# Lookup-weight feed-forward, multi-head attention, and a gated block with ternary feed-forward

A Trainium2 kernel in raw Bass, and a series of changes to it. Each change is traced through the code, then its result is given.

The kernel runs three blocks in turn on a residual `acc` kept in SBUF: a gated feed-forward whose weights come from a 16-entry table, a 16-head attention, and a last block with a key-value gate and a ternary-weight feed-forward. Large products are split into rounded upper and lower halves: the scalar engine writes the upper half, gpsimd or the vector engine subtracts to get the lower half, and the tensor engine sums the products in PSUM. In the last block the feed-forward covers four groups of 512 tokens with five hidden slices each, so `n` runs from 0 to 19. Each slice passes from `fc_done` to `relu_done`, `h_done`, `hh_done` and `hl_done`, and `outputs(g)` raises `y_done` by two per group. The halves of odd groups go to `hts_hi[1]` and `hts_lo[1]`, allocated from the space that `kv` and `w_raw` have released, and only semaphore waits keep the two uses apart.

## The inputs

The reference program's inputs, by name, type and shape:

~~~text
L0_attn_resid_pre: float32 [2, 1024, 256]
L0_attn_W_Q: float32 [16, 256, 128]
L0_attn_W_K: float32 [16, 256, 128]
L0_attn_W_V: float32 [16, 256, 128]
L0_attn_W_O: float32 [16, 128, 256]
L0_attn_b_Q: float32 [16, 128]
L0_attn_b_K: float32 [16, 128]
L0_attn_b_V: float32 [16, 128]
L0_attn_b_O: float32 [256]
L0_ffn_lut: float32 [16]
L0_ffn_gate_idx: int32 [688, 256]
L0_ffn_up_idx: int32 [688, 256]
L0_ffn_down_idx: int32 [256, 688]
L1_attn_W_in: float32 [256, 768]
L1_attn_b_in: float32 [768]
L1_attn_W_out: float32 [256, 256]
L1_attn_b_out: float32 [256]
L1_attn_gamma: float32 [256]
L1_attn_beta: float32 [256]
L1_ffn_w_fc: float32 [640, 256]
L1_ffn_w_proj: float32 [256, 640]
~~~

## The kernel

This version passes the check below. Parts that the changes do not touch are left out, as marked.

~~~python
from contextlib import ExitStack
import concourse.bass as bass
from concourse import mybir
F32 = mybir.dt.float32
F32R = mybir.dt.float32r
I32 = mybir.dt.int32
ALU = mybir.AluOpType
ACT = mybir.ActivationFunctionType
AX = mybir.AxisListType
P = 128
B, S, D = 2, 1024, 256
T = B * S // P
KT = D // P
H, DH = 16, 128
CH = 512
EPS = 1e-5
SCALE = float(DH) ** -0.5
INTER = 688
IT = 6
ISIZE = [115] * 4 + [114] * 2
IOFF = [sum(ISIZE[:i]) for i in range(IT)]
LUT = 16
HID = 640
HT = HID // P
class Unit:
# ... lines 26 to 28 left out
    def __add__(self, d):
        return Unit(self.h, self.o + d)
    def exists(self):
        return not isinstance(self.h, int) or 0 <= 2 * self.h + self.o < 2 * H
# ... lines 33 to 36 left out
    def has_head(self, d=0):
        return not isinstance(self.h, int) or 0 <= self.head(d) < H
def wait(eng, sem, value):
    if not isinstance(value, int) or value > 0:
        eng.wait_ge(sem, value)
def split_products(pe, out, parts, **flags):
    n = len(parts)
    for i, (whi, wlo, xhi, xlo) in enumerate(parts):
        pe.matmul(out, whi, xhi, start=(i == 0), stop=False, **flags)
        pe.matmul(out, whi, xlo, start=False, stop=False, **flags)
        last = pe.matmul(out, wlo, xhi, start=False, stop=(i == n - 1), **flags)
    return last
def front_block(nc, x, idx, lut, b_o, ident_d, acc, xt_hi, xt_lo, ident):
    G = 4
    TG = T // G
    WG = KT * INTER
    WCOLS = 2 * WG + IT * D
    with ExitStack() as ctx:
        def sb(name, shape, dt=F32):
            return ctx.enter_context(nc.sbuf_tensor(name, shape, dt))
        def pb(name, shape):
            return ctx.enter_context(nc.psum_tensor(name, shape, F32))
        def sem(name):
            return ctx.enter_context(nc.semaphore(name))
# ... lines 61 to 87 left out
        stats_done = sem("f_stats_done")
        var_done = sem("f_var_done")
        std_done = sem("f_std_done")
        rstd_done = sem("f_rstd_done")
        xn_done = sem("f_xn_done")
        xt_tr = sem("f_xt_tr")
        xt_hi_done = sem("f_xt_hi_done")
        xt_lo_done = sem("f_xt_lo_done")
        bo_done = sem("f_bo_done")
        dlut_done = sem("f_dlut_done")
        bits_done = sem("f_bits_done")
        cand_done = sem("f_cand_done")
        sel_done = sem("f_sel_done")
        whi_done = sem("f_whi_done")
        wlo_done = sem("f_wlo_done")
        gate_done = sem("f_gate_done")
        up_done = sem("f_up_done")
        silu_done = sem("f_silu_done")
        h_done = sem("f_h_done")
        hhi_done = sem("f_hhi_done")
        hlo_done = sem("f_hlo_done")
        down_step = sem("f_down_step")
        acc_done = sem("f_acc_done")
        PIECES = [(o + i * n, n) for o, n in ((0, WG // 4), (WG, WG // 4), (2 * WG, IT * D // 4))
                  for i in range(4)]
# ... lines 113 to 116 left out
        def _(sp):
            sp.dma_start(lut_sb[:, :], lut[0, :].partition_broadcast(P)).then_inc(lut_in, 16)
            x_v = x.rearrange("(g t p) d -> g p t d", p=P, t=TG)
            for g in range(G):
                sp.dma_start(acc[:, g * TG:(g + 1) * TG, :], x_v[g]).then_inc(x_in[g], 16)
            sp.dma_start(bo[:, :], b_o[0, :].partition_broadcast(P)).then_inc(bo_in, 16)
        @block.scalar
        def _(act):
            act.dma_start(ident[:, :], ident_d).then_inc(ident_in, 16)
            for i, (a, b) in enumerate(((0, WG), (WG, 2 * WG), (2 * WG, WCOLS))):
                act.dma_start(idx_sb[:, a:b], idx[:, a:b]).then_inc(idx_in[i], 16)
            for g in range(G):
                act.wait_ge(var_done, g + 1)
                act.activation(std[:, g * TG:(g + 1) * TG], veps[:, g * TG:(g + 1) * TG],
                               ACT.Sqrt).then_inc(std_done, 1)
            def xt_upper(n):
                g, kt = n // KT, n % KT
                act.wait_ge(xt_tr, n + 1)
                act.activation(xt_hi[:, kt, g * CH:(g + 1) * CH], gate[n % 2][:, :],
                               ACT.Copy).then_inc(xt_hi_done, 1)
            def candidates(m):
                cols = PIECES[m][1]
                act.wait_ge(bits_done, 4 * m + 1)
                if m >= 2:
                    act.wait_ge(sel_done, 7 * (m - 1))
                if m >= 3:
                    act.wait_ge(whi_done, m - 2)
                    act.wait_ge(wlo_done, m - 2)
                for j in range(LUT // 2):
                    act.activation(candidate(m, j, cols), bit[:, m % 2, 0, 0:cols], ACT.Identity,
                                   bias=lut_sb[:, 2 * j:2 * j + 1],
                                   scale=dlut[:, j:j + 1]).then_inc(cand_done, 1)
            act.wait_ge(dlut_done, 1)
            candidates(0)
            for m, (off, cols) in enumerate(PIECES):
                if m < G:
                    for kt in range(KT):
                        xt_upper(KT * m + kt)
                if m + 1 < len(PIECES):
                    candidates(m + 1)
                act.wait_ge(sel_done, 7 * (m + 1))
                act.activation(w_hi[:, off:off + cols], candidate(m, 0, cols),
                               ACT.Copy).then_inc(whi_done, 1)
            with act.Fori(0, G) as c:
                for i in range(IT):
                    m = ISIZE[i]
                    act.wait_ge(gate_done, c * IT + i + 1)
                    if i >= 2:
                        act.wait_ge(h_done, c * IT + i - 1)
                    act.activation(sg[0:m, i % 2, :], gate[i % 2][0:m, :],
                                   ACT.Silu).then_inc(silu_done, 1)
                    act.wait_ge(h_done, c * IT + i + 1)
                    act.activation(ht_hi[0:m, i, :], h32[0:m, i % 2, :],
                                   ACT.Copy).then_inc(hhi_done, 1)
        @block.gpsimd
        def _(pool):
            pool.wait_ge(bo_in, 16)
            for m, (off, cols) in enumerate(PIECES):
                if m < G:
                    pool.wait_ge(xn_done, m + 1)
                    t = acc[:, m * TG:(m + 1) * TG, :]
                    pool.tensor_tensor(t, t, bo[:, :].unsqueeze(1).to_broadcast([P, TG, D]),
                                       ALU.add).then_inc(bo_done, 1)
                pool.wait_ge(whi_done, m + 1)
                pool.tensor_tensor(w_lo[:, off:off + cols], candidate(m, 0, cols),
                                   w_hi[:, off:off + cols].bitcast(F32), ALU.subtract).then_inc(wlo_done, 1)
            with pool.Fori(0, G) as c:
                for i in range(IT):
                    m = ISIZE[i]
                    pool.wait_ge(hhi_done, c * IT + i + 1)
                    pool.tensor_tensor(ht_lo[0:m, i, :], h32[0:m, i % 2, :],
                                       ht_hi[0:m, i, :].bitcast(F32), ALU.subtract).then_inc(hlo_done, 1)
        @block.vector
        def _(dve):
# ... lines 191 to 201 left out
            dve.tensor_tensor(dlut[:, :], lut_sb[:, :].rearrange("p (j two) -> p j two", two=2)[:, :, 1],
                              lut_sb[:, :].rearrange("p (j two) -> p j two", two=2)[:, :, 0],
                              ALU.subtract).then_inc(dlut_done, 1)
            for g in range(G):
                ts = range(g * TG, (g + 1) * TG)
# ... lines 207 to 227 left out
            for m, (off, cols) in enumerate(PIECES):
                if m + 1 < len(PIECES):
                    bits(m + 1)
                for n in range(KT * m, KT * (m + 1) if m < G else 0):
                    g, kt = n // KT, n % KT
                    dve.wait_ge(xt_hi_done, n + 1)
                    dve.tensor_tensor(xt_lo[:, kt, g * CH:(g + 1) * CH], gate[n % 2][:, :],
                                      xt_hi[:, kt, g * CH:(g + 1) * CH].bitcast(F32),
                                      ALU.subtract).then_inc(xt_lo_done, 1)
                n = 7 * m
                for b, step in ((1, 1), (2, 2), (3, 4)):
# ... lines 239 to 261 left out
        def _(pe):
            pe.wait_ge(ident_in, 16)
            for n in range(G * KT):
                g, kt = n // KT, n % KT
                pe.wait_ge(xn_done, g + 1)
                if n >= 2:
                    pe.wait_ge(xt_lo_done, n - 1)
                for t in range(TG):
                    last = pe.transpose(gate[n % 2][:, t * P:(t + 1) * P],
                                        xn[:, g * TG + t, kt * P:(kt + 1) * P], ident[:, :])
                last.then_inc(xt_tr, 1)
            pe.wait_ge(xt_lo_done, G * KT)
            wg_hi, wu_hi = (w_hi[:, o:o + WG].rearrange("p (k n) -> p k n", k=KT) for o in (0, WG))
            wg_lo, wu_lo = (w_lo[:, o:o + WG].rearrange("p (k n) -> p k n", k=KT) for o in (0, WG))
            wd_hi = w_hi[:, 2 * WG:WCOLS].rearrange("p (k n) -> p k n", k=IT)
            wd_lo = w_lo[:, 2 * WG:WCOLS].rearrange("p (k n) -> p k n", k=IT)
            pe.wait_ge(wlo_done, 8)
            def down_products(c, i):
                m = ISIZE[i]
                pe.wait_ge(hlo_done, c * IT + i + 1)
                for t in range(TG):
                    o = down[:, t, 0:D]
                    hi, lo = ht_hi[0:m, i, t * P:(t + 1) * P], ht_lo[0:m, i, t * P:(t + 1) * P]
                    pe.matmul(o, hi, wd_hi[0:m, i, :], start=(i == 0), stop=False)
                    pe.matmul(o, hi, wd_lo[0:m, i, :], start=False, stop=False)
                    last = pe.matmul(o, lo, wd_hi[0:m, i, :], start=False, stop=(i == IT - 1))
                last.then_inc(down_step, 1)
            with pe.Fori(0, G) as c:
                xs = [(xt_hi[:, kt, bass.ds(c * CH, CH)], xt_lo[:, kt, bass.ds(c * CH, CH)])
                      for kt in range(KT)]
                for i in range(IT):
                    cols = slice(IOFF[i], IOFF[i] + ISIZE[i])
                    if i >= 2:
                        pe.wait_ge(h_done, c * IT + i - 1)
                    split_products(pe, gate[i % 2][0:ISIZE[i], :],
                                   [(wg_hi[:, kt, cols], wg_lo[:, kt, cols], *xs[kt]) for kt in range(KT)]
                                   ).then_inc(gate_done, 1)
                    split_products(pe, up[i % 2][0:ISIZE[i], :],
                                   [(wu_hi[:, kt, cols], wu_lo[:, kt, cols], *xs[kt]) for kt in range(KT)]
                                   ).then_inc(up_done, 1)
                pe.wait_ge(wlo_done, len(PIECES))
                pe.wait_ge(acc_done, c)
                for i in range(IT):
                    down_products(c, i)
def heads_block(nc, w_qkv, w_o, tri_d, cos_d, sin_d, rec_rows, acc, xt_hi, xt_lo, ident):
    QT = S // P
    K0, Q0, K1, Q1, V0, V1 = range(6)
    KMAT, QMAT = 0, 1
    MQKV = KT * DH
    RAW = 3 * MQKV + 3
    LAG = 2
    TJ = [0, 1, 2, 3, 4, 6, 8, 10, 12]
    JOBS = [("proj", 1, K0), ("tr", -1, 8), ("tr", -1, 9),
# ... lines 315 to 321 left out
    with ExitStack() as ctx:
        def sb(name, shape, dt=F32):
            return ctx.enter_context(nc.sbuf_tensor(name, shape, dt))
        def sem(name):
            return ctx.enter_context(nc.semaphore(name))
# ... lines 327 to 354 left out
        scores = [ctx.enter_context(nc.psum_tensor(f"a_scores{i}", [P, S], F32)) for i in range(2)]
        banks = [ctx.enter_context(nc.psum_tensor(f"a_bank{i}", [P, CH], F32)) for i in range(4)]
# ... lines 357 to 424 left out
        def _(sp):
            def load_qkv(n):
                wait(sp, wlo_done, n * 2)
                sp.dma_start(raw[:, :], w_qkv[bass.ds(n, 1), :, :].rearrange("o p c -> p (o c)")
                             ).then_inc(raw_in, 16)
            def load_o(n):
                wait(sp, wolo_done, n)
                sp.dma_start(raw_o[:, :], w_o[bass.ds(n, 1), :, :].rearrange("o p c -> p (o c)")
                             ).then_inc(raw_o_in, 16)
            def spread(u, c):
                sp.wait_ge(rec_done, u.count(2, c + 1))
                sp.dma_start(rec_rows[c, :].rearrange("(t p) -> p t", p=P),
                             rec[:, c, :], allow_slow_non_contiguous=True).then_inc(rec_out, 16)
                sp.wait_ge(rec_out, u.count(32, 16 * c + 16))
                sp.dma_start(rec_bc[:, c, :], rec_rows[c, :].partition_broadcast(P)
                             ).then_inc(rec_in[c], 16)
            def slot(u):
                if (u + -1).exists():
                    spread(u + -1, 1)
                if u.o % 2 and u.has_head(2):
                    load_qkv(u.head(2))
                if not u.exists():
                    return
                if u.o % 2 == 0:
                    load_o(u.head())
                spread(u, 0)
            load_qkv(0)
            sp.dma_start(tri[:, :], tri_d).then_inc(tri_in, 16)
            sp.dma_start(cos[:, :], cos_d).then_inc(tables_in, 16)
            sp.dma_start(sin[:, :], sin_d).then_inc(tables_in, 16)
            slot(Unit(0, -1))
            slot(Unit(0, 0))
            slot(Unit(0, 1))
            with sp.Fori(1, H - 1) as h:
                slot(Unit(h, 0))
                slot(Unit(h, 1))
            slot(Unit(H - 1, 0))
            slot(Unit(H - 1, 1))
            slot(Unit(H, 0))
        @block.scalar
        def _(act):
# ... lines 466 to 477 left out
            def slot(u):
# ... lines 479 to 523 left out
                for j in range(QT):
# ... lines 525 to 541 left out
                    if u.exists() and u.o % 2 and j == 1:
                        act.wait_ge(raw_o_in, u.head() * 16 + 16)
                        if (v_ + -1).exists():
                            act.wait_ge(out_done, (v_ + -1).count(4, 4))
                        act.activation(wo_hi[:, :], raw_o[:, :], ACT.Copy).then_inc(wohi_done, 1)
                    if u.exists() and u.o % 2 == 0 and u.has_head(1):
                        if j == 6:
# ... lines 549 to 563 left out
        def _(pool):
            def weights_lo(a, b, done):
                pool.wait_ge(whi_done, done)
                pool.tensor_tensor(w_lo[:, a:b, :, :],
                                   raw[:, a * MQKV:b * MQKV].rearrange("p (m k n) -> p m k n", m=b - a, k=KT),
                                   w_hi[:, a:b, :, :].bitcast(F32), ALU.subtract).then_inc(wlo_done, 1)
            def slot(u):
                n, v_ = u + 1, u + -1
# ... lines 572 to 583 left out
                def qk_lower(m):
# ... lines 585 to 587 left out
                    pool.tensor_tensor(qk_lo[:, n.batch, mat, r], rot_a[:, m % 2, :],
                                       qk_hi[:, n.batch, mat, r].bitcast(F32),
                                       ALU.subtract).then_inc(qklo_done, 1)
                for j in range(QT):
                    if n.exists() and 3 <= j <= 6:
# ... lines 593 to 601 left out
                    if u.exists() and u.o % 2 and j == 1:
                        pool.wait_ge(wohi_done, u.head() + 1)
                        pool.tensor_tensor(wo_lo[:, :], raw_o[:, :], wo_hi[:, :].bitcast(F32),
                                           ALU.subtract).then_inc(wolo_done, 1)
                    if u.exists() and u.o % 2 == 0 and u.has_head(1):
                        if j == 6:
# ... lines 608 to 623 left out
        def _(dve):
            def slot(u):
# ... lines 626 to 683 left out
                def z_lower(c):
                    dve.wait_ge(zhi_done, v_.count(2, c + 1))
                    r = slice(c * CH, (c + 1) * CH)
                    dve.tensor_tensor(z_lo[:, r], z[:, c, :], z_hi[:, r].bitcast(F32),
                                      ALU.subtract).then_inc(zlo_done, 1)
                def add_out(q):
                    dve.wait_ge(out_done, v_.count(4, q + 1))
# ... lines 691 to 831 left out
def back_block(nc, w_in_d, b_q_d, b_kv_d, w_out_d, b_out_d, gb_d, w_fc_d, w_proj_d, cos_d, sin_d, out,
               acc, xt_hi, xt_lo, ident):
    G = 4
    TG = T // G
    TB = S // P
    R = D // 4
    NW = HID * D
    with ExitStack() as ctx:
        def sb(name, shape, dt=F32):
            return ctx.enter_context(nc.sbuf_tensor(name, shape, dt))
        def pb(name, shape):
            return ctx.enter_context(nc.psum_tensor(name, shape, F32))
        def sem(name):
            return ctx.enter_context(nc.semaphore(name))
# ... lines 846 to 849 left out
        rstd = sb("b_rstd", [P, 2, T])
        xn = sb("b_xn", [P, T, D])
        yt = sb("b_yt", [P, 2, CH])
        yt_hi = sb("b_yt_hi", [P, KT, B * S], F32R)
        yt_lo = sb("b_yt_lo", [P, KT, B * S], F32R)
        w_in = sb("b_w_in", [P, KT * 3 * D])
        w_in_hi = sb("b_w_in_hi", [P, KT, 3 * D], F32R)
        w_in_lo = sb("b_w_in_lo", [P, KT, 3 * D], F32R)
        gb = sb("b_gb", [P, 2 * KT])
        b_q = sb("b_b_q", [P, KT])
        b_kv = sb("b_b_kv", [P, 2 * D])
        b_out = sb("b_b_out", [P, D])
        rot = sb("b_rot", [P, 2, 2, TB, R])
        cos = sb("b_cos", [P, TB, R])
        sin = sb("b_sin", [P, TB, R])
        squares = sb("b_squares", [P, 2, TB])
        norms = sb("b_norms", [P, 2, TB])
        normp = sb("b_normp", [P, TB])
        inv = sb("b_inv", [P, TB])
        a_col = sb("b_a_col", [P, KT])
        w_out = sb("b_w_out", [P, KT, D])
        w_a = sb("b_w_a", [P, KT, D])
        w_a_hi = sb("b_w_a_hi", [P, KT, D], F32R)
        w_a_lo = sb("b_w_a_lo", [P, KT, D], F32R)
        w_ter = sb("b_w_ter", [P, 2, HT * D], F32R)
        wsum = sb("b_wsum", [P, 2])
        wmean = sb("b_wmean", [P, 2])
        thr = sb("b_thr", [P, 2])
        nthr = sb("b_nthr", [P, 2])
        ones = sb("b_ones", [P, P])
        r32 = sb("b_r32", [P, 2, CH])
        h32 = sb("b_h32", [P, 2, CH])
        ht_hi = sb("b_ht_hi", [P, HT, CH], F32R)
        ht_lo = sb("b_ht_lo", [P, HT, CH], F32R)
        with nc.sbuf_tensor("b_kv", [P, TB, 2 * D], F32) as kv, \
                nc.sbuf_tensor("b_w_raw", [P, 2, HT * D], F32) as w_raw:
            pass
        hts_hi = [ht_hi, sb("b_ht_hi1", [P, HT, CH], F32R)]
        hts_lo = [ht_lo, sb("b_ht_lo1", [P, HT, CH], F32R)]
        trb = [pb(f"b_tr{i}", [P, CH]) for i in range(2)]
        kvb = [pb(f"b_kvb{i}", [P, CH]) for i in range(2)]
        qb = [pb(f"b_qb{i}", [P, CH]) for i in range(2)]
        small = pb("b_small", [P, CH])
        sqb = pb("b_sqb", [P, CH])
        w_in_in = sem("b_w_in_in")
        small_in = sem("b_small_in")
        w_raw_in = sem("b_w_raw_in")
        stat = sem("b_stat")
        var_done = sem("b_var_done")
        std_done = sem("b_std_done")
        rstd_done = sem("b_rstd_done")
# ... lines 901 to 943 left out
        def rotate(eng, m, done, b):
            re, im = (kvs[b][:, :, m * D + i * R:m * D + (i + 1) * R] for i in (0, 1))
            base = 6 * b
            wait(eng, done, base)
            eng.tensor_tensor(rot[:, m, 0, :, :], re, cos[:, :, :], ALU.mult).then_inc(done, 1)
            eng.tensor_tensor(rot[:, m, 1, :, :], im, sin[:, :, :], ALU.mult).then_inc(done, 1)
            eng.wait_ge(done, base + 1)
            eng.tensor_tensor(re, re, sin[:, :, :], ALU.mult).then_inc(done, 1)
            eng.wait_ge(done, base + 2)
            eng.tensor_tensor(im, im, cos[:, :, :], ALU.mult).then_inc(done, 1)
            eng.wait_ge(done, base + 4)
            eng.tensor_tensor(im, im, re, ALU.add).then_inc(done, 1)
            eng.wait_ge(done, base + 5)
            eng.tensor_tensor(re, rot[:, m, 0, :, :], rot[:, m, 1, :, :], ALU.subtract).then_inc(done, 1)
        @block.sync
        def _(sp):
            sp.dma_start(w_raw[:, 0, :], w_fc_d).then_inc(w_raw_in, 16)
            sp.dma_start(w_raw[:, 1, :], w_proj_d).then_inc(w_raw_in, 16)
            sp.dma_start(w_in[:, :], w_in_d).then_inc(w_in_in, 16)
            sp.dma_start(gb[:, :], gb_d).then_inc(small_in, 16)
            sp.dma_start(b_q[:, :], b_q_d).then_inc(small_in, 16)
            sp.dma_start(b_kv[:, :], b_kv_d[0, :].partition_broadcast(P)).then_inc(small_in, 16)
            sp.dma_start(b_out[:, :], b_out_d[0, :].partition_broadcast(P)).then_inc(small_in, 16)
            sp.dma_start(cos[:, :, :], cos_d).then_inc(small_in, 16)
            sp.dma_start(sin[:, :, :], sin_d).then_inc(small_in, 16)
            sp.dma_start(w_out[:, :, :], w_out_d).then_inc(small_in, 16)
            for g in range(G):
                sp.wait_ge(out_done, 2 * g + 2)
                sp.dma_start(out_v[g], acc[:, g * TG:(g + 1) * TG, :]).then_inc(stored, 16)
            sp.wait_ge(stored, 16 * G)
        SMALL = 16 * 7
        @block.scalar
        def _(act):
            def roots(which, g):
                act.wait_ge(var_done, G * which + g + 1)
                s = slice(g * TG, (g + 1) * TG)
                act.activation(std[:, which, s], veps[:, which, s], ACT.Sqrt).then_inc(std_done, 1)
            def upper(which, g, kt):
                n = KT * (G * which + g) + kt
                r = slice(g * CH, (g + 1) * CH)
                act.wait_ge(tr_done, n + 1)
                if which == 0:
                    act.activation(xt_hi[:, kt, r], trb[n % 2][:, :], ACT.Copy).then_inc(thi_done, 1)
                    return
                if g:
                    act.wait_ge(tlo_done, n - KT + 1)
                act.activation(yt[:, kt, :], trb[n % 2][:, :], ACT.Identity, bias=gb[:, KT + kt:KT + kt + 1],
                               scale=gb[:, kt:kt + 1]).then_inc(shift_done, 1)
                act.wait_ge(shift_done, KT * g + kt + 1)
                act.activation(yt_hi[:, kt, r], yt[:, kt, :], ACT.Copy).then_inc(thi_done, 1)
            for g in range(G):
                roots(0, g)
            act.wait_ge(w_in_in, 16)
            act.activation(w_in_hi[:, :, :], w_in[:, :].rearrange("p (k n) -> p k n", k=KT),
                           ACT.Copy).then_inc(wih_done, 1)
            for g in range(G):
                for kt in range(KT):
# ... lines 1001 to 1003 left out
            for m in range(2):
                act.activation(ht_hi[:, :, :].rearrange("p a b -> p (a b)")[:, m * HT * D:(m + 1) * HT * D],
                               w_raw[:, m, :], ACT.Abs, accum_out=wsum[:, m:m + 1]).then_inc(wsum_done, 1)
            act.wait_ge(small_in, SMALL)
            for g in range(G):
                for kt in range(KT):
                    upper(1, g, kt)
            def weights_a_hi(b):
                act.wait_ge(wa_done, 2 * (b + 1))
                if b:
                    act.wait_ge(y_done, 4)
                act.activation(w_a_hi[:, :, :], w_a[:, :, :], ACT.Copy).then_inc(wah_done, 1)
            for g in range(G):
                for t in range(g * TG, (g + 1) * TG):
                    act.wait_ge(kv_done, t + 1)
                    for m in range(2):
                        if t or m:
                            act.wait_ge(sq_done, 2 * t + m)
                        act.activation(sqb[:, 0:D], kvs[t // TB][:, t % TB, m * D:(m + 1) * D], ACT.Square,
                                       accum_out=squares[:, m, t % TB:t % TB + 1]).then_inc(sq_done, 1)
                for half in range(KT):
                    n = KT * g + half
# ... lines 1026 to 1032 left out
                    act.activation(yt_hi[:, half, g * CH:(g + 1) * CH], yt[:, half, :],
                                   ACT.Copy).then_inc(qh_done, 1)
                if g % 2:
                    act.wait_ge(sq_done, 2 * (g + 1) * TG)
                    wait(act, inv_done, g // 2)
                    act.activation(norms[:, :, :], squares[:, :, :], ACT.Sqrt).then_inc(norms_done, 1)
                if g == 3:
                    weights_a_hi(0)
            def relu(n):
                act.wait_ge(fc_done, n + 1)
                act.wait_ge(wmean_done, 1)
                if n >= 2:
                    act.wait_ge(h_done, n - 1)
                act.activation(r32[:, n % 2, :], fcb[n % 4][:, :], ACT.Relu,
                               scale=wmean[:, 0:1]).then_inc(relu_done, 1)
            def hidden_upper(n):
                act.wait_ge(h_done, n + 1)
                wait(act, y_done, 2 * (n // HT - 1))
                if n == HT:
                    act.wait_ge(a_done, 1)
                act.activation(hts_hi[n // HT % 2][:, n % HT, :], h32[:, n % 2, :], ACT.Copy).then_inc(hh_done, 1)
            relu(0)
            for n in range(G * HT):
                if n + 1 < G * HT:
                    relu(n + 1)
                if n == 2 * HT + 2:
                    weights_a_hi(1)
                hidden_upper(n)
        @block.gpsimd
        def _(pool):
            pool.memset(ones[:, :], 1.0).then_inc(ones_done, 1)
            pool.wait_ge(wih_done, 1)
            pool.tensor_tensor(w_in_lo[:, :, :], w_in[:, :].rearrange("p (k n) -> p k n", k=KT),
                               w_in_hi[:, :, :].bitcast(F32), ALU.subtract).then_inc(wil_done, 1)
            pool.wait_ge(small_in, SMALL)
            for g in range(G):
                t = acc[:, g * TG:(g + 1) * TG, :]
                pool.wait_ge(norm1, g + 1)
                pool.tensor_tensor(t, t, xn[:, g * TG:(g + 1) * TG, :], ALU.add).then_inc(res_done, 1)
                pool.wait_ge(res_done, 2 * g + 1)
                pool.tensor_tensor(t, t, b_out[:, :].unsqueeze(1).to_broadcast([P, TG, D]),
                                   ALU.add).then_inc(res_done, 1)
            for b in range(B):
                pool.wait_ge(sq_done, 2 * TB * (b + 1))
                rotate(pool, 1, rotv, b)
            def gated_lower(b):
                pool.wait_ge(wah_done, b + 1)
                pool.tensor_tensor(w_a_lo[:, :, :], w_a[:, :, :], w_a_hi[:, :, :].bitcast(F32),
                                   ALU.subtract).then_inc(wal_done, 1)
            gated_lower(0)
            pool.wait_ge(tern, 5)
            for n in range(G * HT):
                if n == 2 * HT + 2:
                    gated_lower(1)
                pool.wait_ge(hh_done, n + 1)
                g = n // HT % 2
                pool.tensor_tensor(hts_lo[g][:, n % HT, :], h32[:, n % 2, :],
                                   hts_hi[g][:, n % HT, :].bitcast(F32), ALU.subtract).then_inc(hl_done, 1)
        @block.vector
        def _(dve):
            def statistics(which, g, src):
                ts = range(g * TG, (g + 1) * TG)
                base = 2 * (G * which + g)
                for t in ts:
                    last = dve.bn_stats(stats[:, which, t, :], src[:, t, :])
                last.then_inc(stat, 1)
                dve.wait_ge(stat, base + 1)
                for t in ts:
                    last = dve.bn_aggr(mv[:, which, t, :], stats[:, which, t, :])
                last.then_inc(stat, 1)
                dve.wait_ge(stat, base + 2)
                s = slice(g * TG, (g + 1) * TG)
                dve.tensor_scalar(veps[:, which, s], mv[:, which, s, 1], EPS, None,
                                  ALU.add).then_inc(var_done, 1)
# ... lines 1107 to 1115 left out
            def lower(which, g, kt):
# ... lines 1117 to 1119 left out
                if which == 0:
                    dve.tensor_tensor(xt_lo[:, kt, r], trb[n % 2][:, :], xt_hi[:, kt, r].bitcast(F32),
                                      ALU.subtract).then_inc(tlo_done, 1)
                else:
                    dve.tensor_tensor(yt_lo[:, kt, r], yt[:, kt, :], yt_hi[:, kt, r].bitcast(F32),
                                      ALU.subtract).then_inc(tlo_done, 1)
            for g in range(G):
                statistics(0, g, acc)
# ... lines 1128 to 1142 left out
            def ternary_weights():
# ... lines 1144 to 1147 left out
                dve.tensor_scalar(thr[:, :], wmean[:, :], 0.7, None, ALU.mult)
                dve.tensor_scalar(nthr[:, :], wmean[:, :], -0.7, None, ALU.mult).then_inc(tern, 1)
                dve.wait_ge(tern, 1)
                neg = ht_lo[:, :, :].rearrange("p a b -> p (a b)")
                for m in range(2):
                    s = slice(m * HT * D, (m + 1) * HT * D)
                    dve.tensor_scalar(neg[:, s], w_raw[:, m, :], nthr[:, m:m + 1], None,
                                      ALU.is_lt).then_inc(tern, 1)
                    dve.wait_ge(tern, 2 * m + 2)
                    dve.scalar_tensor_tensor(out=w_ter[:, m, :], in0=w_raw[:, m, :], scalar=thr[:, m:m + 1],
                                             in1=neg[:, s].bitcast(F32), op0=ALU.is_gt,
                                             op1=ALU.subtract).then_inc(tern, 1)
            def gated_weights(b):
                dve.wait_ge(a_done, b + 1)
                dve.tensor_scalar(a_col[:, :], small[:, 4 + KT * b:4 + KT * (b + 1)], 0.5, 0.5, ALU.mult,
                                  ALU.add).then_inc(acol_done, 1)
                dve.wait_ge(acol_done, b + 1)
                if b:
                    dve.wait_ge(wal_done, b)
                for half in range(KT):
                    dve.tensor_scalar(w_a[:, half, :], w_out[:, half, :], a_col[:, half:half + 1], None,
                                      ALU.mult).then_inc(wa_done, 1)
            def inverse_norms(b):
                dve.wait_ge(norms_done, b + 1)
                wait(dve, a_done, b)
                dve.tensor_tensor(normp[:, :], norms[:, 0, :], norms[:, 1, :],
                                  ALU.mult).then_inc(inv_done, 1)
                dve.wait_ge(inv_done, 2 * b + 1)
                dve.reciprocal(inv[:, :], normp[:, :]).then_inc(inv_done, 1)
            def products(b):
                dve.wait_ge(rotv, 6 * b + 6)
                dve.wait_ge(rotk, 6 * b + 6)
                dve.tensor_tensor(kvs[b][:, :, 0:D], kvs[b][:, :, 0:D], kvs[b][:, :, D:2 * D],
                                  ALU.mult).then_inc(prod_done, 1)
            dve.wait_ge(small_in, SMALL)
            for g in range(G):
                if g == 2:
                    dve.wait_ge(tr_done, 2 * KT * G)
                    dve.wait_ge(res_done, 2 * G)
                for t in range(g * TG, (g + 1) * TG):
                    dve.wait_ge(kv_proj, t + 1)
                    dve.tensor_tensor(kvs[t // TB][:, t % TB, :], kv_banks[t % 4][:, :], b_kv[:, :],
                                      ALU.add).then_inc(kv_done, 1)
                for half in range(KT):
                    n = KT * g + half
                    dve.wait_ge(qh_done, n + 1)
                    r = slice(g * CH, (g + 1) * CH)
                    dve.tensor_tensor(yt_lo[:, half, r], yt[:, half, :], yt_hi[:, half, r].bitcast(F32),
                                      ALU.subtract).then_inc(ql_done, 1)
                if g == 0:
                    ternary_weights()
                if g % 2:
                    dve.wait_ge(sq_done, 2 * TB * (g // 2 + 1))
                    rotate(dve, 0, rotk, g // 2)
                if g == 1:
# ... lines 1203 to 1206 left out
            inverse_norms(1)
            def hidden(n):
                dve.wait_ge(relu_done, n + 1)
                if n >= 2:
                    dve.wait_ge(hl_done, n - 1)
                dve.scalar_tensor_tensor(out=h32[:, n % 2, :], in0=r32[:, n % 2, :],
                                         scalar=wmean[:, 1:2], in1=r32[:, n % 2, :],
                                         op0=ALU.mult, op1=ALU.mult).then_inc(h_done, 1)
            def add_output(n):
                dve.wait_ge(y_done, n + 1)
                dve.wait_ge(res_done, 2 * G)
                t = acc[:, 2 * n:2 * n + 2, :]
                dve.tensor_tensor(t, t, kvb[n % 2][:, :].rearrange("p (t n) -> p t n", t=2),
                                  ALU.add).then_inc(out_done, 1)
            for n in range(G * HT):
                if n == HT:
                    products(1)
                if n == 2 * HT:
                    gated_weights(1)
                hidden(n)
                if n >= HT and n % HT == HT - 1:
                    for k in range(2):
                        add_output(2 * (n // HT - 1) + k)
            for k in range(2):
                add_output(2 * (G - 1) + k)
        @block.tensor
        def _(pe):
            for which, done in ((0, norm1), (1, norm2)):
                for g in range(G):
                    pe.wait_ge(done, g + 1)
                    for kt in range(KT):
                        n = KT * (G * which + g) + kt
                        if n >= 2:
                            pe.wait_ge(tlo_done, n - 1)
                        for t in range(TG):
                            last = pe.transpose(trb[n % 2][:, t * P:(t + 1) * P],
                                                xn[:, g * TG + t, kt * P:(kt + 1) * P], ident[:, :])
                        last.then_inc(tr_done, 1)
            def column_gate(b):
                pe.wait_ge(prod_done, b + 1)
                pe.wait_ge(inv_done, 2 * b + 2)
                if b == 0:
                    pe.wait_ge(wmean_done, 1)
                for half in range(KT):
                    for t in range(TB):
                        last = pe.matmul(small[:, 4 + KT * b + half:5 + KT * b + half],
                                         kvs[b][:, t, half * P:(half + 1) * P], inv[:, t:t + 1],
                                         start=(t == 0), stop=(t == TB - 1))
                last.then_inc(a_done, 1)
            pe.wait_ge(wil_done, 1)
            for g in range(G):
                pe.wait_ge(tlo_done, KT * (G + g + 1))
                for t in range(g * TG, (g + 1) * TG):
                    if t >= 4:
                        pe.wait_ge(kv_done, t - 3)
                    elif t == 2:
                        pe.wait_ge(tlo_done, 2 * KT * G)
                    r = slice(t * P, (t + 1) * P)
                    split_products(pe, kv_banks[t % 4][:, :],
                                   [(yt_hi[:, kt, r], yt_lo[:, kt, r], w_in_hi[:, kt, D:3 * D],
                                     w_in_lo[:, kt, D:3 * D]) for kt in range(KT)]).then_inc(kv_proj, 1)
                for half in range(KT):
                    n = KT * g + half
                    if n >= 2:
                        pe.wait_ge(q_done, n - 1)
                    r, c = slice(g * CH, (g + 1) * CH), slice(half * P, (half + 1) * P)
                    split_products(pe, qb[half][:, :],
                                   [(w_in_hi[:, kt, c], w_in_lo[:, kt, c], yt_hi[:, kt, r], yt_lo[:, kt, r])
                                    for kt in range(KT)]).then_inc(q_proj, 1)
                if g == 0:
                    pe.wait_ge(ones_done, 1)
# ... lines 1278 to 1281 left out
            w_proj = w_ter[:, 1, :].rearrange("p (k n) -> p k n", k=HT)
            def hidden(n):
                g, i = n // HT, n % HT
                r = slice(g * CH, (g + 1) * CH)
                if n >= 4:
                    pe.wait_ge(relu_done, n - 3)
                for kt in range(KT):
                    w = w_fc[:, kt, i * P:(i + 1) * P]
                    pe.matmul(fcb[n % 4][:, :], w, xt_hi[:, kt, r], start=(kt == 0), stop=False)
                    last = pe.matmul(fcb[n % 4][:, :], w, xt_lo[:, kt, r], start=False,
                                     stop=(kt == KT - 1))
                last.then_inc(fc_done, 1)
            def outputs(g):
                pe.wait_ge(wal_done, g // 2 + 1)
                pe.wait_ge(ql_done, KT * (g + 1))
                for k in range(2):
                    if g:
                        pe.wait_ge(out_done, 2 * g + k - 1)
                    for i in range(2):
                        t = 2 * k + i
                        o = kvb[k][:, i * D:(i + 1) * D]
                        r = slice(g * CH + t * P, g * CH + (t + 1) * P)
                        for half in range(KT):
                            pe.matmul(o, yt_hi[:, half, r], w_a_hi[:, half, :], start=(half == 0), stop=False)
                            pe.matmul(o, yt_hi[:, half, r], w_a_lo[:, half, :], start=False, stop=False)
                            pe.matmul(o, yt_lo[:, half, r], w_a_hi[:, half, :], start=False, stop=False)
                        if t == 0:
                            pe.wait_ge(hl_done, HT * (g + 1))
                        for j in range(HT):
                            s = slice(t * P, (t + 1) * P)
                            pe.matmul(o, hts_hi[g % 2][:, j, s], w_proj[:, j, :], start=False, stop=False)
                            last = pe.matmul(o, hts_lo[g % 2][:, j, s], w_proj[:, j, :], start=False,
                                             stop=(j == HT - 1))
                    last.then_inc(y_done, 1)
            pe.wait_ge(tern, 5)
            pe.wait_ge(kv_done, T)
            pe.wait_ge(q_done, KT * G)
            for n in range(4):
                hidden(n)
            column_gate(0)
            hidden(4)
            for g in range(G):
                if g + 1 < G:
                    for i in range(HT):
                        hidden(HT * (g + 1) + i)
                outputs(g)
                if g == 0:
                    column_gate(1)
def build(nc, x, w_qkv, w_o, b_o, lut, idx, w_in, b_q, b_kv, w_out, b_out, gb, w_fc, w_proj,
          ident_d, tri_d, cos_t, sin_t, cos_r, sin_r, out):
    rec_rows = nc.dram_tensor("rec_rows", [2, CH], F32, kind="Internal").ap()
    with ExitStack() as ctx:
        def sb(name, shape, dt=F32):
            return ctx.enter_context(nc.sbuf_tensor(name, shape, dt))
        acc = sb("acc", [P, T, D])
        xt_hi = sb("xt_hi", [P, KT, B * S], F32R)
        xt_lo = sb("xt_lo", [P, KT, B * S], F32R)
        ident = sb("ident", [P, P])
        front_block(nc, x, idx, lut, b_o, ident_d, acc, xt_hi, xt_lo, ident)
        heads_block(nc, w_qkv, w_o, tri_d, cos_t, sin_t, rec_rows, acc, xt_hi, xt_lo, ident)
        back_block(nc, w_in, b_q, b_kv, w_out, b_out, gb, w_fc, w_proj, cos_r, sin_r, out,
                   acc, xt_hi, xt_lo, ident)
def kernel(**inputs):
# ... lines 1345 to 1398 left out
    for name, v in arrays.items():
        args.append(nc.dram_tensor(name, v.shape, _mybir.dt.from_np(v.dtype), kind="ExternalInput").ap())
    out = nc.dram_tensor("out", (B * S, D), F32, kind="ExternalOutput").ap()
# ... lines 1402 to 1405 left out
~~~

## The check

Each version is built for the chip and then run in the instruction-level simulator with its race detector on. The run must end, and the outputs must be finite and agree with the reference within bounds. A version can fail by a data race (a PSUM bank conflict among them), a semaphore race, a deadlock, NaN or inf, wrong values, a read of memory that it has not written, or a refusal by the build. The simulator fills memory that was never written with NaN and refuses most reads of bytes that still belong to an earlier tile.

## Change 1, to the kernel above

~~~diff
--- before.py
+++ after.py
@@ -1224,7 +1224,7 @@
                 if n == 2 * HT:
                     gated_weights(1)
                 hidden(n)
-                if n >= HT and n % HT == HT - 1:
+                if n >= HT and n % HT == 1:
                     for k in range(2):
                         add_output(2 * (n // HT - 1) + k)
             for k in range(2):
@@ -1316,15 +1316,16 @@
             pe.wait_ge(tern, 5)
             pe.wait_ge(kv_done, T)
             pe.wait_ge(q_done, KT * G)
-            for n in range(4):
+            column_gate(0)
+            for n in range(HT):
                 hidden(n)
-            column_gate(0)
-            hidden(4)
             for g in range(G):
                 if g + 1 < G:
-                    for i in range(HT):
+                    for i in range(HT - 1):
                         hidden(HT * (g + 1) + i)
                 outputs(g)
+                if g + 1 < G:
+                    hidden(HT * (g + 1) + HT - 1)
                 if g == 0:
                     column_gate(1)
 def build(nc, x, w_qkv, w_o, b_o, lut, idx, w_in, b_q, b_kv, w_out, b_out, gb, w_fc, w_proj,
~~~

The change issues `column_gate(0)` before the first `hidden` calls on the tensor engine, moves each later group's last `hidden` after `outputs(g)`, and runs `add_output` after the second `hidden` of a group. Two things are to be checked: whether the waits on `y_done`, `fc_done`, `relu_done` and `out_done` form no cycle, and whether `column_gate(0)` still reads `kvs[0]` before `hts_hi[1]` or `hts_lo[1]` overwrites shared bytes.

The tensor engine issues `hidden` 5 to 8, `outputs(0)`, then `hidden(9)`, and likewise for later groups. `outputs(0)`, `outputs(1)` and `outputs(2)` need `hl_done` 5, 10 and 15, so `hidden_upper` 4, 9 and 14. Those stand behind `relu` 5, 10 and 15, whose products `hidden(5)`, `hidden(10)` and `hidden(15)` are issued ahead of the respective `outputs`. The vector engine stops after `hidden(6)`; `hidden(8)` needs `relu_done` 5, already passed. `weights_a_hi(1)` follows `relu(13)`, and `hidden(13)` precedes `outputs(1)`. The `out_done` values 1 and 2 come from step 6, 3 and 4 from step 11, and 5 and 6 from step 16. No circle forms.

`inverse_norms(1)` holds the vector engine for `a_done` 1 before its `hidden` loop, so `column_gate(0)` depends on no `hidden` result and may go first. Its last matmul raises `a_done`, and the Trainium skill (TensorE: Matmul & The Clock Gate) has matmuls complete in program order. `hidden_upper(5)`, the first writer of `hts_hi[1]`, has `act.wait_ge(a_done, 1)`; the first `hts_lo[1]` write waits for `hh_done` 6 behind it. The shared bytes are read before either write.

Verdict: it passes the check.

Result: the version passed the check.

## Change 2, to the kernel above

~~~diff
--- before.py
+++ after.py
@@ -1224,7 +1224,7 @@
                 if n == 2 * HT:
                     gated_weights(1)
                 hidden(n)
-                if n >= HT and n % HT == HT - 1:
+                if n >= HT and n % HT == 1:
                     for k in range(2):
                         add_output(2 * (n // HT - 1) + k)
             for k in range(2):
~~~

The change makes the vector engine run the pair of `add_output` calls after the second `hidden` of each later group instead of after the last. Two things are to be checked: whether the tensor engine can issue all `HT` `hidden` calls ahead of `outputs(g)` while the vector engine waits on `y_done`, and whether `out_done` still keeps `outputs` from overwriting a `kvb` bank before `add_output` reads it.

The vector engine now stops after `hidden(6)` with `h_done` at 7, waiting for `y_done` 1 and 2. Ahead of `outputs(0)` the tensor engine issues `hidden` 5 to 9, which wait for `relu_done` 2 to 6. `relu(n)` needs `h_done` n - 1, so `relu(5)`, the sixth, needs only 4. `outputs(0)` also needs `hl_done` 5, from slices 0 to 4.

At step 11 `h_done` is 12; `hidden(14)` needs `relu_done` 11, and `relu(10)` needs `h_done` 9. At step 16 `h_done` is 17; `hidden(19)` needs `relu_done` 16, and `relu(15)` needs 14. `weights_a_hi(1)` stops the scalar engine only after `relu(13)`. Every `y_done` value is reachable.

The calls still run as `add_output(0)` to `add_output(7)`, each raising `out_done` once and reading `kvb[n % 2]` after `y_done` n + 1. For g ≥ 1, `outputs(g)` waits for `out_done` 2g + k - 1 before writing `kvb[k]`. That count is the increment of `add_output(2 * (g - 1) + k)`, the previous reader of the same bank, so each bank is read before it is rewritten.

Verdict: it passes the check.

Result: the version passed the check.

## Change 3, to the kernel above

~~~diff
--- before.py
+++ after.py
@@ -1055,7 +1055,7 @@
             for n in range(G * HT):
                 if n + 1 < G * HT:
                     relu(n + 1)
-                if n == 2 * HT + 2:
+                if n == 2 * HT:
                     weights_a_hi(1)
                 hidden_upper(n)
         @block.gpsimd
~~~

The change moves the scalar engine's `weights_a_hi(1)` call two iterations earlier, to `n == 2 * HT`, while `gated_lower(1)` stays at `2 * HT + 2`. Two things are to be checked: whether `wa_done` and `y_done` can reach the values `weights_a_hi(1)` awaits with the scalar engine stopped there, and whether `w_a_hi` and `w_a_lo` are rewritten only after `outputs(1)` has read them.

At n = 10 the scalar engine has run `relu(11)` and `hidden_upper(9)`, so `relu_done` is 12 and `hh_done` is 10. It then waits for `wa_done` 4 and `y_done` 4. `gated_weights(1)` gives `wa_done` 4 ahead of vector `hidden(10)`; it needs `a_done` 2, from `column_gate(1)`, which the tensor engine issues ahead of `hidden(10)`, and `wal_done` 1, from `gated_lower(0)`.

For `y_done` 4, the tensor engine must pass `hidden(14)`, which needs `relu_done` 11, and `outputs(1)`. The latter needs `hl_done` 10, which gpsimd reaches from `hh_done` 10, and `out_done` 1 and 2, which the vector engine gives after `hidden(9)`. `gated_lower(1)` comes later, at n = 12, and holds up none of these. Both values arrive.

`outputs(0)` and `outputs(1)` read the first `w_a_hi` and `w_a_lo`; `y_done` 4 counts the last matmul of all four column pairs. `w_a_hi` is rewritten after that wait. `gated_lower(1)` waits for `wah_done` 2, so `w_a_lo` follows it, and `outputs(2)` takes the new halves after `wal_done` 2.

Verdict: it passes the check.

Result: the version passed the check.

## Change 4, to the kernel above

~~~diff
--- before.py
+++ after.py
@@ -1186,7 +1186,7 @@
                     dve.wait_ge(res_done, 2 * G)
                 for t in range(g * TG, (g + 1) * TG):
                     dve.wait_ge(kv_proj, t + 1)
-                    dve.tensor_tensor(kvs[t // TB][:, t % TB, :], kv_banks[t % 4][:, :], b_kv[:, :],
+                    dve.tensor_tensor(kvs[t // TB][:, t % TB, :], kvb[t % 2][:, :], b_kv[:, :],
                                       ALU.add).then_inc(kv_done, 1)
                 for half in range(KT):
                     n = KT * g + half
~~~

The change makes the vector engine's bias add for the kv projection read `kvb[t % 2]` in place of `kv_banks[t % 4]`, and leaves the tensor engine's side as it was. Two things are to be checked: whether `kvb[t % 2]` is the bank the tensor engine filled for every `t`, and whether the `kv_proj` and `kv_done` waits keep that bank from being written while it is read.

The tensor engine writes `kv_banks[t % 4]`, a cycle of four banks, while `kvb` is built with `range(2)`. The wait on `tlo_done` at `t == 2` belongs to the two `trb` banks, which the transposes used, so t = 0 and 1 fill the `kvb` pair and t = 2 and 3 fill `trb`. The vector engine's add for t = 2 now reads `kvb[0]`, which holds the product of t = 0. Two of every four tokens' tiles would get the wrong product.

The same mismatch breaks the ordering. Before the product for t = 4 goes into `kvb[0]`, the tensor engine executes `pe.wait_ge(kv_done, t - 3)`, with value 1. The add for t = 0 satisfies it. The add for t = 2, which also reads `kvb[0]`, raises `kv_done` only to 3, and its own wait for `kv_proj` 3 bounds its start, not its end.

A tensor-engine write and a vector read of one bank across the same quadrants are therefore unordered, which the Trainium skill (PSUM — Partial Sum Buffer) lists as a collision. The race is met while the block runs; the wrong products would show only in the outputs.

Verdict: it fails with a data race.

Result: the version failed with a data race.

~~~text
PsumBankConflict: PSUM bank conflict (core 0): PE WRITE(b_kvb0) and the earlier DVE READ(b_kvb0) both use PSUM bank 2, partitions 0-31, and nothing orders them: the earlier instruction is DVE instruction #2276 and engine PE is only synchronized with DVE instructions through #2274. Two engines may not access one 2048-byte PSUM bank within the same 32-partition quadrant at the same time, reads included and whether or not their bytes overlap (here partitions 0-127 on DVE and 0-127 on PE): the bank is one single-ported RAM per partition and the hardware does not arbitrate. On trn2 the NEFF runs to completion and NRT reports TRAINIUM_NC_ERROR_TYPE_PSUM_COLLISION (NRT_EXEC_COMPLETED_WITH_ERR, code 1004), a colliding read can return corrupted data and a colliding Activation or DVE write is mostly dropped; measured for every pairing of a PE write, an Activation read or write and a DVE read or write in one block, clean across quadrants and across banks. Order the two with a semaphore wait, or put them on different banks. (neuron-cc's scheduler fences such pairs, in a pass concourse does not run; Tile serializes the accesses to each PSUM bank.)
[cut]
~~~
